# A change to a kernel

A Trainium2 kernel in Tile. Each change is traced through the code before it is run; then its result is given, and at the end why.

## The inputs

From the reference program:

~~~python
kernel_name = 'mk_decoder_postln_d2_seqx_r4_b2a90a'
~~~

The reference program's inputs, by name, type and shape:

~~~text
x: float32 [4, 512, 256]
ctx_1024: float32 [4, 64, 256]
mask_Bx1xSxS2_bf0: bool [4, 1, 512, 64]
L0_attn_W_qkv: float32 [256, 768]
L0_attn_b_qkv: float32 [768]
L0_attn_W_out: float32 [256, 256]
L0_attn_b_out: float32 [256]
L0_xattn_Wq: float32 [256, 256]
L0_xattn_bq: float32 [256]
L0_xattn_Wk: float32 [256, 256]
L0_xattn_bk: float32 [256]
L0_xattn_Wv: float32 [256, 256]
L0_xattn_bv: float32 [256]
L0_xattn_Wo: float32 [256, 256]
L0_xattn_bo: float32 [256]
L0_ffn_routing_W: float32 [8, 256]
L0_ffn_expert_bias: float32 [8]
L0_ffn_sW1: float32 [256, 128]
L0_ffn_sb1: float32 [128]
L0_ffn_sW2: float32 [128, 256]
L0_ffn_sb2: float32 [256]
L0_ffn_rW1: float32 [8, 256, 128]
L0_ffn_rb1: float32 [8, 128]
L0_ffn_rW2: float32 [8, 128, 256]
L0_ffn_rb2: float32 [8, 256]
L1_attn_W: float32 [768, 256]
L1_attn_b: float32 [768]
L1_xattn_q_w: float32 [256, 256]
L1_xattn_q_b: float32 [256]
L1_xattn_k_w: float32 [256, 256]
L1_xattn_k_b: float32 [256]
L1_xattn_v_w: float32 [256, 256]
L1_xattn_v_b: float32 [256]
L1_xattn_o_w: float32 [256, 256]
L1_xattn_o_b: float32 [256]
L1_ffn_w_router: float32 [256, 8]
L1_ffn_w1: float32 [8, 256, 512]
L1_ffn_w3: float32 [8, 256, 512]
L1_ffn_w2: float32 [8, 512, 256]
L1_ffn_sw1: float32 [256, 512]
L1_ffn_sw3: float32 [256, 512]
L1_ffn_sw2: float32 [512, 256]
~~~

## The kernel

This version passes the check below. Parts that the changes do not touch are left out, as marked.

~~~python
from contextlib import ExitStack
from itertools import cycle
import concourse.bass as bass
import concourse.tile as tile
from concourse import mybir
from concourse._compat import with_exitstack
from concourse.masks import make_identity
F32 = mybir.dt.float32
F32R = mybir.dt.float32r
BF16 = mybir.dt.bfloat16
U8 = mybir.dt.uint8
I32 = mybir.dt.int32
AF = mybir.ActivationFunctionType
ALU = mybir.AluOpType
AX = mybir.AxisListType
P = 128
B, S, D, H, DH = 4, 512, 256, 16, 16
SC = 64
NT = S // P
E0, H0 = 8, 128
E1, H1 = 8, 512
WIN = 64
EPS = 1e-5
NEG = -1e30
X0 = 0.45
LAG, WLEN = 0.2, (1.0, 1.0, 1.0, 0.6)
TP, WT = 1.05, (2.3, 3.3, 4.3, 5.3)
EL, DOWN, MT, ML = 1.0, 4, 0.0, 1.0
SH = ((0, 4.3, 0.5), (1, 5.3, 0.6))
ALIAS = {"x": "t"}
JT = (2 * B * S + E1 * (P - 1)) // P
STOP = None
@with_exitstack
def decoder_kernel(ctx: ExitStack, tc: tile.TileContext, a: dict, out: bass.AP):
    nc = tc.nc
    def bc(ap, axis, n):
        ap = ap.unsqueeze(axis)
        shape = list(ap.shape)
        shape[axis] = n
        return ap.to_broadcast(shape)
    cpool = ctx.enter_context(tc.tile_pool(name="const", bufs=1))
    act = ctx.enter_context(tc.tile_pool(name="acts", bufs=1))
    small = ctx.enter_context(tc.tile_pool(name="small", bufs=3))
    dram = ctx.enter_context(tc.tile_pool(name="dram", bufs=1, space=bass.MemoryType.DRAM))
    ps = {}
    def psum(name, **n_banks):
        if ps:
            ps["stack"].close()
        ps.update(n=n_banks, stack=ExitStack())
        ps["pool"] = ps["stack"].enter_context(
            tc.tile_pool(name=name, bufs=1, space=bass.MemoryType.PSUM, reuse_waits="tile")
        )
    def bank(name, dt=F32, tag="t"):
        tag = ALIAS.get(tag, tag) if "o" in ps["n"] else tag
        return ps["pool"].tile([P, 512], dt, tag=tag, name=name, bufs=ps["n"][tag])
    def banks(name, dt=F32):
        return ps["pool"].tile([P, 2, 512], dt, tag="s", name=name, bufs=ps["n"]["s"])
    ctx.callback(lambda: ps["stack"].close())
    psum("ps1", s=2, t=3, o=1)
    def load(name, pool=None, tag=None):
        t = (pool or cpool).tile(list(a[name].shape), F32, tag=tag or name, name=name + "_sb")
        nc.sync.dma_start(out=t, in_=a[name])
        return t
    def load_rows(name, pool=None, tag=None):
        t = (pool or cpool).tile(
            [P, a[name].shape[-1]], F32, tag=tag or name, name=name + "_sb"
        )
        nc.sync.dma_start(out=t, in_=a[name].partition_broadcast(P))
        return t
    def fl(ap):
        n = len(ap.shape) - 1
        if n == 1:
            return ap
        names = " ".join(f"a{i}" for i in range(n))
        return ap.rearrange(f"p {names} -> p ({names})")
    def slot(pool, tag, n, name):
        return pool.tile([P, 2, n], F32R, tag=tag, name=name)
    def staging(pool, tag, bufs):
        return lambda name: pool.tile([P, 1024], F32, tag=tag, name=name, bufs=bufs)
    def quarters(t):
        parts = cycle(t[:, i * 1024 : (i + 1) * 1024] for i in range(4))
        return lambda name: next(parts)
    def load_split(name, room, stage, off=0, eng="act"):
        shape = list(a[name].shape)
        n = 1
        for k in shape[1:]:
            n *= k
        src = a[name]
        if len(shape) > 2:
            names = " ".join(f"a{i}" for i in range(len(shape) - 1))
            src = src.rearrange(f"p {names} -> p ({names})")
        for o in range(0, n, 1024):
            m = min(1024, n - o)
            f = stage(f"{name}_f{o}")[:, :m]
            nc.sync.dma_start(out=f, in_=src[:, o : o + m])
            hi, lo = (room[:, i, off + o : off + o + m] for i in range(2))
            if eng == "act":
                nc.scalar.copy(hi, f)
            else:
                nc.vector.tensor_copy(hi, f)
            (nc.gpsimd if eng == "pool" else nc.vector).tensor_tensor(
                out=lo, in0=f, in1=hi.bitcast(F32), op=ALU.subtract
            )
        parts = [room[:, i, off : off + n] for i in range(2)]
        if len(shape) == 3:
            return tuple(v.rearrange("p (a b) -> p a b", a=shape[1]) for v in parts)
        if len(shape) == 4:
            return tuple(
                v.rearrange("p (a b c) -> p a b c", a=shape[1], b=shape[2]) for v in parts
            )
        return tuple(parts)
    def split(pool, shape, src, tag, name, bufs=2):
        hi = pool.tile(shape, F32R, tag=tag + "h", name=name + "h", bufs=bufs)
        lo = pool.tile(shape, F32R, tag=tag + "l", name=name + "l", bufs=bufs)
        nc.scalar.copy(hi, src)
        nc.vector.tensor_tensor(out=lo, in0=src, in1=hi.bitcast(F32), op=ALU.subtract)
        return hi, lo
    def mm3(o, terms, start=True, stop=True):
        n = len(terms)
        for i, ((lh, ll), (rh, rl)) in enumerate(terms):
            nc.tensor.matmul(o, lhsT=lh, rhs=rh, start=start and i == 0, stop=False)
            nc.tensor.matmul(o, lhsT=lh, rhs=rl, start=False, stop=False)
            nc.tensor.matmul(o, lhsT=ll, rhs=rh, start=False, stop=stop and i == n - 1)
    def part(hl, f):
        return f(hl[0]), f(hl[1])
    xs = [act.tile([P, NT, D], F32, tag=f"x{b}", name=f"x{b}") for b in range(B)]
    ident = cpool.tile([P, P], F32, tag="ident", name="ident")
    make_identity(nc, ident)
    ident_r = cpool.tile([P, P], F32R, tag="identr", name="identr")
    nc.vector.tensor_copy(ident_r, ident)
    ident_b = cpool.tile([P, P], BF16, tag="identb", name="identb")
    nc.vector.tensor_copy(ident_b, ident)
    tmp = xs[3][:, 0, :P]
    nc.gpsimd.memset(tmp, 0.0)
    nc.gpsimd.affine_select(
# ... lines 136 to 138 left out
    causal = cpool.tile([P, P], BF16, tag="causal", name="causal")
    nc.vector.tensor_copy(causal, tmp)
    wtmp = xs[3][:, 1, :SC]
    nc.gpsimd.memset(wtmp, 0.0)
    nc.gpsimd.affine_select(
# ... lines 144 to 150 left out
    window = cpool.tile([P, 1, SC], BF16, tag="window", name="window")
    nc.vector.tensor_copy(window[:, 0], wtmp)
    zero_b = cpool.tile([P, P], BF16, tag="zerob", name="zerob")
    nc.vector.memset(zero_b, 0.0)
    own = cpool.tile([P, 8], F32, tag="own", name="own")
# ... lines 156 to 164 left out
    tri = cpool.tile([P, 8, 8], F32, tag="tri", name="tri")
# ... lines 166 to 170 left out
    powc = cpool.tile([P, 2, 32], F32, tag="powc", name="powc")
    nc.gpsimd.memset(powc[:, 0], -0.5)
    nc.gpsimd.memset(powc[:, 1], 0.5)
    def transposed(b, pool, bias=None, q0=0, nq=NT, bufs=1, tag="t", name="x"):
        n = nq * P
        hi = pool.tile([P, 2, n], F32R, tag=f"{name}Th", name=f"{name}T{b}{q0}h", bufs=bufs)
        lo = pool.tile([P, 2, n], F32R, tag=f"{name}Tl", name=f"{name}T{b}{q0}l", bufs=bufs)
        per = min(2, 4 // nq)
        for c0 in range(0, 2, per):
            tp = bank(f"tp{name}{b}{q0}{c0}", tag=tag)
            cs = slice(c0, c0 + per)
            for c in range(c0, c0 + per):
                for q in range(nq):
                    o = (c - c0) * n + q * P
                    nc.tensor.transpose(
                        tp[:, o : o + P], xs[b][:, q0 + q, c * P : (c + 1) * P], ident
                    )
            tv = tp[:, : per * n].rearrange("p (c t) -> p c t", c=per)
# ... lines 189 to 192 left out
        if bias is not None:
            x = xs[b][:, q0 : q0 + max(nq, 2)] if nq > 1 else xs[b]
            nc.gpsimd.tensor_tensor(out=x, in0=x, in1=bc(bias, 1, x.shape[1]), op=ALU.add)
        return hi, lo
    def layernorm(b, y, final=False, name="", qs=range(NT)):
        name = f"{name}{b}{qs[0]}"
        mv = small.tile([P, NT, 2], F32, tag="mv", name=f"mv{name}")
        for q in qs:
            st = small.tile([P, 6], F32, tag="st", name=f"st{name}{q}")
            nc.vector.bn_stats(out=st, in_=y[:, q])
            nc.vector.bn_aggr(out=mv[:, q, :], in_=st)
        rs = small.tile([P, NT], F32, tag="rs", name=f"rs{name}")
        s = slice(qs[0], qs[-1] + 1)
        nc.vector.tensor_scalar_add(rs[:, s], mv[:, s, 1], EPS)
        nc.gpsimd.tensor_tensor(out=rs[:, s], in0=rs[:, s], in1=powc[:, 0, s], op=ALU.pow)
        for q in qs:
            nc.vector.tensor_scalar(
                out=xs[b][:, q], in0=y[:, q], scalar1=mv[:, q, 0:1], scalar2=rs[:, q : q + 1],
                op0=ALU.subtract, op1=ALU.mult,
            )
            if final:
                t = b * NT + q
                nc.sync.dma_start(out=out[t * P : (t + 1) * P, :], in_=xs[b][:, q])
    def residual(b, y):
        x = fl(xs[b]).rearrange("p (n k) -> p n k", n=2)
        nc.vector.tensor_tensor(out=x, in0=y, in1=x, op=ALU.add)
    def quarter(y, q):
        return y[:, q // 2, (q % 2) * D : (q % 2 + 1) * D]
    def top2(lg, n, name):
        g = w["gk"].tile([P, n, 8, 8], F32, tag="tk_g", name=f"tg{name}", bufs=1)
        e = w["gk"].tile([P, n, 8, 8], F32, tag="tk_e", name=f"te{name}", bufs=1)
        other, mine = bc(lg, 2, 8), bc(lg, 3, 8)
        nc.vector.tensor_tensor(out=g, in0=other, in1=mine, op=ALU.is_gt)
        nc.vector.tensor_tensor(out=e, in0=other, in1=mine, op=ALU.is_equal)
        nc.vector.tensor_tensor(out=e, in0=e, in1=bc(tri, 1, n), op=ALU.mult)
        nc.vector.tensor_add(g, g, e)
        m = small.tile([P, n, 8], F32, tag="tk_m", name=f"tm{name}", bufs=1)
        nc.vector.tensor_reduce(out=m, in_=g, op=ALU.add, axis=AX.X)
        nc.vector.tensor_scalar(out=m, in0=m, scalar1=2.0, scalar2=None, op0=ALU.is_lt)
        return m
    def router(b, xT, wr, name):
        p = bank(f"lg{name}{b}", tag="h")
        mm3(
            p[:8],
            [(part(wr, lambda v: v[:, kc, :]), part(xT, lambda v: v[:, kc, :])) for kc in range(2)],
        )
        t = w["gk"].tile([P, S], F32, tag="lgT", name=f"lgT{name}{b}")
        nc.scalar.copy(t[:8], p[:8])
        p = bank(f"lt{name}{b}", tag="h")
        for q in range(NT):
            nc.tensor.transpose(p[:, q * 8 : (q + 1) * 8], t[:8, q * P : (q + 1) * P], ident[:8, :8])
        return p[:, : NT * 8].rearrange("p (q e) -> p q e", q=NT)
    def run(g):
        for _ in g:
            pass
    def emit(*items):
        events, seen = [], set()
        for k, (t0, t1, g, n, *_) in enumerate(items):
            for i in range(n):
                events.append((t0 + (t1 - t0) * i / n, k, i + 1 == n))
        for t, k, last in sorted(events):
            g = items[k][2]
            if len(items[k]) > 4 and k not in seen:
                close(items[k][4])
            seen.add(k)
            next(g, None)
            if last:
                run(g)
    def self_attention(pool, early, wts, prepare):
        wqkv, bqkv, wout, bout = wts
        st = []
        for n in range(2):
            t = early.tile([P, 8, 2, 64], F32R, tag=f"st{n}", name=f"st{n}", bufs=1)
            nc.gpsimd.memset(t.bitcast(F32), 0.0)
            if n:
                nc.gpsimd.memset(t[:, :, :, 32:34].bitcast(F32), 1.0)
            st.append(t)
        nms = []
        for i in range(2):
            nm = pool.tile([P, NT, 2, 64], F32R, tag=f"nm{i}", name=f"nm{i}", bufs=1)
            nc.gpsimd.memset(nm.bitcast(F32), 0.0)
            nms.append(nm)
        VW = DH + 1
        vas = []
        for i in range(2):
            va = pool.tile([P, 16, (NT - 1) * VW + 32], F32, tag=f"va{i}", name=f"va{i}", bufs=1)
            nc.gpsimd.memset(va, 0.0)
            for q in range(NT):
                nc.gpsimd.memset(va[:, :, q * VW + DH], 1.0)
            vas.append(va)
        scale = (2 * D) ** -0.5
        def project(b, pr, res):
            toks = slice(2 * pr * P, 2 * (pr + 1) * P)
            xf = early.tile([P, 2, 2 * P], F32, tag="xf", name=f"xf{b}{pr}")
            nc.sync.dma_start(out=xf, in_=a["xT"][:, b, :, toks])
            xT = split(early, [P, 2, 2 * P], xf, "x0", f"x0{b}{pr}", bufs=1)
            if pr == 0:
                nc.sync.dma_start(
                    out=xs[b], in_=a["x"][b * S : (b + 1) * S].rearrange("(q p) d -> p q d", p=P)
                )
            yield
            vst = early.tile([P, 2, D], F32, tag="vst", name=f"vst{b}{pr}", bufs=1)
            fs = []
            pb = bank(f"pv{b}{pr}")
            for i in range(2):
# ... lines 298 to 310 left out
                f = early.tile([P, 2, H, DH], F32, tag="qkf", name=f"qkf{b}{pr}{i}", bufs=2)
                nc.vector.tensor_tensor(out=fl(f), in0=pa, in1=bqkv[:, :512], op=ALU.add)
                fs.append(f)
                yield
            nc.vector.tensor_tensor(
# ... lines 316 to 318 left out
            vd = dram.tile([2 * P, D], F32, tag="vd", name=f"vd{b}{pr}", bufs=2)
# ... lines 320 to 328 left out
            ts = [
                pool.tile([P, P, H], F32R, tag=f"T{n}", name=f"T{n}{b}{pr}", bufs=4)
                for n in range(2)
            ]
            for hc in range(2):
                cs = slice(8 * hc, 8 * hc + 8)
                for n in range(2):
# ... lines 336 to 354 left out
                    yield
            res["qk"].append([fl(t) for t in ts])
            if pr == 0:
                nc.gpsimd.tensor_tensor(out=xs[b], in0=xs[b], in1=bc(bout, 1, NT), op=ALU.add)
        def maxima(b, res, hl, pr):
            qT, kT = res["qk"][pr]
            h0 = hl * S
            m = small.tile([P, NT, 2], F32, tag="m", name=f"m{b}{pr}{hl}", bufs=4)
# ... lines 363 to 398 left out
        def products(b, res, hl, on):
# ... lines 400 to 402 left out
            for kbs in ((0,), (1,), (2, 3)):
# ... lines 404 to 406 left out
                for pr in range(2):
# ... lines 408 to 417 left out
                    pt = pool.tile([P, 2, S], F32, tag="p", name=f"p{b}{hl}{kbs[0]}{pr}", bufs=3)
                    nc.scalar.activation(pt[:, :, :n], sp[:, :, :n], AF.Exp, scale=scale)
                    for kb, o in zip(kbs, offs):
# ... lines 421 to 424 left out
                        )
                    pts.append(pt)
                for kb, o in zip(kbs, offs):
                    for q in range(NT):
# ... lines 429 to 438 left out
        def output(b, on):
            onv = on.rearrange("p (t c) -> p t c", c=H)
            ot = pool.tile([P, NT, H, DH], F32, tag="ot", name=f"ot{b}")
            for cg in range(4):
# ... lines 443 to 446 left out
                rz = small.tile([P, 4, NT], F32, tag="rz", name=f"rz{b}{cg}")
# ... lines 448 to 453 left out
            for q in range(0, NT, 2):
# ... lines 455 to 466 left out
                for i in range(2):
# ... lines 468 to 474 left out
                    )
                x = fl(xs[b][:, q : q + 2])
                nc.vector.tensor_tensor(out=x, in0=yp, in1=x, op=ALU.add)
                layernorm(b, xs[b], name="sa", qs=range(q, q + 2))
                yield
        res = [dict(qk=[]) for _ in range(B)]
        on = [None] * B
        def attend(b, hl):
            if hl == 0:
                on[b] = pool.tile([P, 4 * S], F32, tag="on", name=f"on{b}")
            yield from products(b, res[b], hl, on[b])
        def later(f, *args):
            yield from f(*args)
# ... lines 488 to 492 left out
        for b in range(B):
            for hl in range(4):
                t = b + hl / 4
                items.append((t, t + 0.25, attend(b, hl), 3))
                if t:
                    for pr in range(2):
                        items.append(
                            (t - 0.25, t - 0.01, later(maxima, b, res[b], hl, pr), 3)
                        )
            if b:
                for pr in range(2):
                    items.append(
                        (b - 0.95 + 0.3 * pr, b - 0.6 + 0.3 * pr, project(b, pr, res[b]), 7)
                    )
                items.append((b, b + 0.25, later(lambda b: output(b, on[b]), b - 1), 6))
                if STOP != 0:
                    items.append((b + X0, b + X0 + 0.4, cross_attention(b - 1, 0), 18))
                    items.append((b + X0 + 0.4, b + X0 + 0.8, cross_attention(b - 1, 2), 18))
        emit(*items)
        return output(B - 1, on[B - 1])
    def context_keys(pool, b, c, k, name):
        kd = []
        for n in range(2):
            t = pool.tile([P, 8, SC], F32R, tag=f"kd{n}", name=f"kd{name}{n}{b}{c}")
            nc.gpsimd.tensor_tensor(
                out=t, in0=bc(k[n][:, c, b * SC : (b + 1) * SC].bitcast(F32), 1, 8),
                in1=bc(own, 2, SC), op=ALU.mult,
            )
            kd.append(fl(t))
        return kd
    def context_values(pool, ctxT, wv, bv, name):
        vds = []
        for b in range(B):
            vd = pool.tile([P, 8, 2, DH + 1], F32, tag=f"vd{b}", name=f"vd{name}{b}", bufs=1)
            nc.gpsimd.memset(vd, 0.0)
            vp = bank(f"cv{name}{b}", tag="x")
            for i in range(2):
# ... lines 530 to 544 left out
                )
            vds.append(vd)
        return vds
    def context_attention(pool, b, q0, nq, qT, vd, mask, wo, name):
# ... lines 549 to 552 left out
        sx = pool.tile([P, nq, 80], F32R, tag="sx", name=f"sx{b_}")
        nc.gpsimd.tensor_copy(sx[:, :, :SC], mask)
        oT = [
            pool.tile([P, 2, n], F32R, tag=f"xT{i}", name=f"oT{b_}{i}") for i in ("h", "l")
        ]
        for c in range(2):
            kd = context_keys(pool, b, c, w["k"], b_)
            nb = f"{b_}{c}"
            mx = small.tile([P, nq, 8], F32, tag=f"mx{nq}", name=f"mx{nb}", bufs=2)
# ... lines 562 to 581 left out
            mT = pool.tile([P, n], F32R, tag="mT", name=f"mT{nb}")
            nc.scalar.copy(mT[:80], tp[:80, :n])
            yield
            pT = pool.tile([P, 4, n], F32, tag="pT", name=f"pT{nb}")
# ... lines 586 to 602 left out
            of = pool.tile([P, nq, P], F32, tag="of", name=f"of{nb}")
# ... lines 604 to 612 left out
            z = small.tile([P, 8 * nq], F32, tag=f"z{nq}", name=f"z{nb}")
# ... lines 614 to 628 left out
        for q in range(nq):
# ... lines 630 to 636 left out
            )
        x = fl(xs[b][:, q0 : q0 + nq])
        nc.vector.tensor_tensor(out=x, in0=yp[:, : nq * D], in1=x, op=ALU.add)
        yield
    def cross_attention(b, q0, nq=2):
        pool = w["lw"]
        n = nq * P
        m8 = pool.tile([P, nq, SC], U8, tag="m8", name=f"m8{b}{q0}")
# ... lines 645 to 647 left out
        mask = pool.tile([P, nq, SC], BF16, tag="mask", name=f"mask{b}{q0}")
# ... lines 649 to 651 left out
        qT = [pool.tile([P, 2, n], F32R, tag=f"q{i}", name=f"q{i}{b}{q0}") for i in ("h", "l")]
# ... lines 653 to 670 left out
        yield from context_attention(pool, b, q0, nq, qT, w["vd"][b], mask, w["wo0"], "a")
        layernorm(b, xs[b], name="xa", qs=range(q0, q0 + nq))
        yield
    def moe0(pool, b, w):
# ... lines 675 to 677 left out
        lg = small.tile([P, NT, E0], F32, tag="lg", name=f"lg0{b}")
        nc.vector.tensor_tensor(out=lg, in0=lp, in1=bc(w["br0"], 1, NT), op=ALU.add)
        m = top2(lg, NT, f"a{b}")
        new = lambda n: small.tile([P, NT, E0], F32, tag="sp_" + n, name=f"sp{n}{b}", bufs=1)
# ... lines 682 to 702 left out
        cf = small.tile([P, NT, E0], F32, tag="cf", name=f"cf{b}", bufs=2)
# ... lines 704 to 708 left out
        cs = w["gk"].tile([P, NT, 64], F32R, tag="cs", name=f"cs{b}", bufs=1)
# ... lines 710 to 718 left out
        cT = w["gk"].tile([P, S], F32R, tag="cT", name=f"cT{b}", bufs=1)[:64]
# ... lines 720 to 732 left out
        def down(hT, e_):
            for q in range(NT):
                tok = slice(q * P, (q + 1) * P)
                mm3(
                    quarter(yp, q),
                    [(part(hT, lambda v: v[:, tok]), part(w["w2a"], lambda v: v[:, e_, :]))],
                    start=False, stop=e_ == E0 and q % 2 == 1,
                )
        prev = None
        for e_ in range(E0 + 1):
# ... lines 743 to 750 left out
            hf = pool.tile([P, S], F32, tag="hf", name=f"hf{b}{e_}", bufs=2)
# ... lines 752 to 756 left out
            hi = pool.tile([P, S], F32R, tag="hTh", name=f"hTh{b}{e_}", bufs=2)
            lo = pool.tile([P, S], F32R, tag="hTl", name=f"hTl{b}{e_}", bufs=2)
# ... lines 759 to 767 left out
        residual(b, yp)
        layernorm(b, xs[b], name="m0")
        yield
    def query_softmax_attention(pool, b, w):
# ... lines 772 to 774 left out
        for n in range(2):
            hi = pool.tile([P, 2, S], F32R, tag=f"qk{n}h", name=f"qk{n}h{b}", bufs=1)
            lo = pool.tile([P, 2, S], F32R, tag=f"qk{n}l", name=f"qk{n}l{b}", bufs=1)
            for c in range(2):
# ... lines 779 to 794 left out
                yield
            qk.append((hi, lo))
        qT, kT = qk
        vh = pool.tile([P, NT, D], F32R, tag="v1h", name=f"v1h{b}", bufs=1)
        vl = pool.tile([P, NT, D], F32R, tag="v1l", name=f"v1l{b}", bufs=1)
        pr = pool.tile([P, 2, NT, S], F32R, tag="pr", name=f"pr{b}", bufs=1)
        ph, pl = pr[:, 0], pr[:, 1]
        for j in range(NT):
# ... lines 803 to 811 left out
            v = pool.tile([P, D], F32, tag="v1", name=f"v1{b}{j}", bufs=1)
# ... lines 813 to 821 left out
            mx = small.tile([P, 1], F32, tag="m1", name=f"m1{b}{j}")
            nc.vector.tensor_reduce(out=mx, in_=sp, op=ALU.max, axis=AX.X, negate=True)
            nc.vector.tensor_scalar_mul(mx, mx, 1.0 / D)
            z = small.tile([P, 1], F32, tag="z1", name=f"z1{b}{j}")
            pf = pool.tile([P, S], F32, tag="pf", name=f"pf{b}{j}", bufs=2)
# ... lines 827 to 836 left out
        for q in range(NT):
# ... lines 838 to 845 left out
            )
            nc.vector.tensor_tensor(out=xs[b][:, q], in0=yp[:, :D], in1=xs[b][:, q], op=ALU.add)
            yield
        layernorm(b, xs[b], name="l1")
        yield
    def rotated(pool, p, bias, rope, which, name):
        t = pool.tile([P, 2, H, 2, 8], F32, tag="of", name=f"wx{name}")
        x, u = t[:, 0], t[:, 1]
        nc.vector.tensor_tensor(out=fl(x), in0=p, in1=bias, op=ALU.add)
        w = pool.tile([P, H, 2, 8], F32, tag="mT", name=f"ww{name}")
# ... lines 856 to 872 left out
    def window_attention(b):
# ... lines 874 to 885 left out
        qT = [pool.tile([P, 2, P], F32R, tag=f"q{i}", name=f"wq{i}{b}") for i in ("h", "l")]
# ... lines 887 to 889 left out
        yield from context_attention(pool, b, 0, 1, qT, w["vd"][b], window, w["co"], "b")
        layernorm(b, xs[b], name="wa")
        yield
    def gates(b, xT, w, m_all, cw_all):
        lg = small.tile([P, NT, E1], F32, tag="lg", name=f"lg1{b}")
# ... lines 895 to 898 left out
        mx = small.tile([P, NT], F32, tag="rmx", name=f"rmx{b}")
# ... lines 900 to 907 left out
    def shared_expert(pool, b, xT, w):
# ... lines 909 to 911 left out
        def down(hT, fc):
            for q in range(NT):
                tok = slice(q * P, (q + 1) * P)
                mm3(
                    quarter(yp, q),
                    [(part(hT, lambda v: v[:, tok]), part(w["s2"], lambda v: v[:, fc, :]))],
                    start=False, stop=fc == 3 and q % 2 == 1,
                )
        prev = None
        for fc in range(4):
# ... lines 922 to 931 left out
            sg = pool.tile([P, S], F32, tag="hf", name=f"sg{b}{fc}", bufs=2)
            nc.scalar.activation(sg, h1, AF.Silu)
            nc.vector.tensor_tensor(out=sg, in0=h3, in1=sg, op=ALU.mult)
            hi = pool.tile([P, S], F32R, tag="hTh", name=f"gTh{b}{fc}", bufs=2)
            lo = pool.tile([P, S], F32R, tag="hTl", name=f"gTl{b}{fc}", bufs=2)
# ... lines 937 to 945 left out
        residual(b, yp)
        nc.sync.dma_start(out=rows(acc, b), in_=xs[b])
        yield
    def dispatch(pool, gk, wp, c, m, cw):
        n = B * NT
        keep = ("gs", "src", "dst", "eid")
        new = lambda shape, name, dt=F32: (wp if name in keep else pool).tile(
            [P] + shape, dt, tag="d_" + name, name="d_" + name
# ... lines 954 to 960 left out
        nc.tensor.matmul(pt[:, : n * E1], lhsT=c["before"], rhs=fl(mb), start=True, stop=True)
# ... lines 962 to 971 left out
            out=g, in0=bc(inc[:, n - 1], 2, 16), in1=bc(c["k16"], 1, E1), op=ALU.is_gt
        )
        ct, st, en = new([E1], "ct"), new([E1], "st"), new([E1], "en")
        nc.vector.tensor_reduce(out=ct, in_=g, op=ALU.add, axis=AX.X)
        g8 = new([E1, E1], "g8")
        nc.vector.tensor_tensor(out=g8, in0=bc(ct, 1, E1), in1=tri, op=ALU.mult)
        nc.vector.tensor_reduce(out=st, in_=g8, op=ALU.add, axis=AX.X)
        nc.vector.tensor_tensor(out=en, in0=st, in1=ct, op=ALU.add)
        ge = new([JT, E1], "ge")
        nc.vector.tensor_tensor(
            out=ge, in0=bc(c["j"], 2, E1), in1=bc(en, 1, JT), op=ALU.is_ge
        )
        ef, eid = new([JT], "ef"), new([JT], "eid", I32)
        nc.vector.tensor_reduce(out=ef, in_=ge, op=ALU.add, axis=AX.X)
        nc.vector.tensor_scalar_min(eid, ef, float(E1 - 1))
        pos = new([n, E1], "pos")
        nc.vector.tensor_tensor(out=pos, in0=inc, in1=pre, op=ALU.add)
        nc.vector.tensor_tensor(out=pos, in0=pos, in1=inc0(c, tot, new), op=ALU.subtract)
        nc.vector.tensor_scalar_mul(st, st, float(P))
        nc.vector.tensor_tensor(out=pos, in0=pos, in1=bc(st, 1, n), op=ALU.add)
        ta, tb = new([n, E1], "ta"), new([n, E1], "tb")
        nc.vector.tensor_scalar(
            out=ta, in0=m, scalar1=-8192.0, scalar2=8192.0, op0=ALU.mult, op1=ALU.add
        )
        nc.vector.tensor_tensor(out=ta, in0=ta, in1=pos, op=ALU.add)
        nc.vector.tensor_tensor(out=tb, in0=pos, in1=m, op=ALU.mult)
        ps_ab = new([2, n], "pab")
        nc.vector.tensor_reduce(out=ps_ab[:, 0], in_=ta, op=ALU.min, axis=AX.X)
        nc.vector.tensor_reduce(out=ps_ab[:, 1], in_=tb, op=ALU.max, axis=AX.X)
        vals = new([2, 2, n], "vals")
        for i, t in enumerate((ta, tb)):
            nc.vector.tensor_tensor(out=t, in0=t, in1=bc(ps_ab[:, i], 2, E1), op=ALU.is_equal)
            nc.gpsimd.tensor_tensor(out=t, in0=t, in1=cw, op=ALU.mult)
            nc.vector.tensor_reduce(out=vals[:, 1, i], in_=t, op=ALU.add, axis=AX.X)
            nc.gpsimd.tensor_scalar(
                out=vals[:, 0, i], in0=c["t16"], scalar1=float(P), scalar2=c["lane1"],
                op0=ALU.mult, op1=ALU.add,
            )
        pi, li, ti = new([2, n], "pi", I32), new([2, n], "li", I32), new([2, n], "ti", I32)
        nc.vector.tensor_copy(pi, ps_ab)
        nc.vector.tensor_scalar(out=li, in0=pi, scalar1=P - 1, scalar2=None, op0=ALU.bitwise_and)
        nc.vector.tensor_scalar(
            out=ti, in0=pi, scalar1=7, scalar2=None, op0=ALU.logical_shift_right
        )
        lf, tf = new([2, n], "lf"), new([2, n], "tf")
        nc.vector.tensor_copy(lf, li)
        nc.vector.tensor_copy(tf, ti)
        tab = bank("d_tab")
        for i in range(2):
            for t0 in range(0, n, 8):
                ts = slice(t0, t0 + 8)
                ln = gk.tile([P, 8, P], F32, tag=("gTh", "gTl")[t0 // 8], name=f"d_ln{i}{t0}", bufs=1)
                oh = pool.tile([P, 8, JT], F32, tag="d_oh", name=f"d_oh{i}{t0}", bufs=1)
                rv = pool.tile([P, 8, 2, JT], F32, tag="d_rv", name=f"d_rv{i}{t0}", bufs=2)
                nc.vector.tensor_tensor(
                    out=oh, in0=bc(c["j"], 1, 8), in1=bc(tf[:, i, ts], 2, JT), op=ALU.is_equal
                )
                for v in range(2):
                    nc.gpsimd.tensor_tensor(
                        out=rv[:, :, v], in0=oh, in1=bc(vals[:, v, i, ts], 2, JT), op=ALU.mult
                    )
                nc.vector.tensor_tensor(
                    out=ln, in0=bc(c["l128"], 1, 8), in1=bc(lf[:, i, ts], 2, P), op=ALU.is_equal
                )
                for u in range(8):
                    nc.tensor.matmul(
                        tab[:, : 2 * JT], lhsT=ln[:, u], rhs=fl(rv[:, u]),
                        start=i + t0 + u == 0, stop=(i, t0, u) == (1, n - 8, 7),
                    )
        tv = new([2, JT], "tv")
        nc.vector.tensor_copy(fl(tv), tab[:, : 2 * JT])
        pd = new([JT], "pd")
        dr, gs = tv[:, 0], new([JT], "gs")
        nc.vector.tensor_copy(gs, tv[:, 1])
        src, dst = new([JT], "src", I32), new([JT], "dst", I32)
        nc.vector.tensor_scalar(
            out=src, in0=dr, scalar1=-1.0, scalar2=0.0, op0=ALU.add, op1=ALU.max
        )
        nc.vector.tensor_scalar(
            out=pd, in0=dr, scalar1=0.0, scalar2=c["spare"], op0=ALU.is_equal, op1=ALU.mult
        )
        nc.vector.scalar_tensor_tensor(
            out=dst, in0=dr, scalar=-1.0, in1=pd, op0=ALU.add, op1=ALU.add
        )
        return src, dst, gs, eid
    def inc0(c, tot, new):
        t = new([B * NT, E1], "tot")
        nc.vector.tensor_copy(t, tot)
        return t
    def expert_tile(pool, j, xd, acc, src, dst, gs, eid, w):
        e = nc.values_load(
            eid[0:1, j : j + 1], engines=[mybir.EngineType.PE], min_val=0, max_val=E1 - 1,
            skip_runtime_bounds_check_because="it is a sum of ones, at most 7 by the minimum",
        )
        own_w = lambda t: t[:, bass.ds(e, 1)]
        xg = pool.tile([P, D], F32, tag="xg", name=f"xg{j}", bufs=3)
        nc.gpsimd.indirect_dma_start(
            out=xg, out_offset=None, in_=xd,
            in_offset=bass.IndirectOffsetOnAxis(ap=src[:, j : j + 1], axis=0),
        )
        tp = bank(f"xt{j}")
        for k in range(2):
            nc.tensor.transpose(tp[:, k * P : (k + 1) * P], xg[:, k * P : (k + 1) * P], ident)
        xt = split(pool, [P, 2, P], tp[:, : 2 * P].rearrange("p (k t) -> p k t", k=2), "xt", f"xt{j}")
        hp = [bank(f"hp{j}{n}", tag="h") for n in range(2)]
        for n in range(2):
            mm3(
                hp[n],
                [
                    (part(xt, lambda v: v[:, k]), part(w[("e1", "e3")[n]][k], lambda v: fl(own_w(v))))
                    for k in range(2)
                ],
            )
        sg = pool.tile([P, H1], F32, tag="esg", name=f"esg{j}", bufs=2)
        nc.scalar.activation(sg, hp[0], AF.Silu)
        nc.vector.tensor_tensor(out=sg, in0=hp[1], in1=sg, op=ALU.mult)
        yield
        ht = bank(f"ht{j}")
        for k in range(4):
            nc.tensor.transpose(ht[:, k * P : (k + 1) * P], sg[:, k * P : (k + 1) * P], ident)
        hT = pool.tile([P, 4, P], F32, tag="ehT", name=f"ehT{j}", bufs=DOWN)
        nc.scalar.copy(fl(hT), ht)
        yield
        yp = bank(f"ey{j}")
        for k in range(4):
            nc.tensor.matmul(
                yp[:, :D], lhsT=hT[:, k], rhs=fl(own_w(w["e2"][k // 2])[:, :, k % 2]),
                start=k == 0, stop=k == 3,
            )
        y = pool.tile([P, D], F32, tag="ye", name=f"ye{j}", bufs=2)
        nc.scalar.activation(y, yp[:, :D], AF.Copy, scale=gs[:, j : j + 1])
        nc.gpsimd.indirect_dma_start(
            out=acc, out_offset=bass.IndirectOffsetOnAxis(ap=dst[:, j : j + 1], axis=0),
            in_=y, in_offset=None, compute_op=ALU.add,
        )
        yield
    def dump():
        for b in range(B):
            nc.sync.dma_start(
                out=out[b * S : (b + 1) * S].rearrange("(q p) d -> p q d", p=P), in_=xs[b]
            )
    w = {}
    stacks = {}
    def open_pool(name, side):
        stacks[name] = ExitStack()
        return stacks[name].enter_context(
            tc.tile_pool(name=name, bufs=1, side=side, reuse_waits="tile")
        )
    def close(*names):
        for name in names:
            stacks.pop(name).close()
    def selectors(pool, stage):
        w["sel"] = pool.tile([P, 4 * P], F32R, tag="sel", name="sel")
        f = stage("sel_f")[:, : 4 * P]
        nc.sync.dma_start(out=f, in_=a["sel"])
        nc.scalar.copy(w["sel"], f)
    def expert_weights(n):
        e8 = lambda pool, tag, n, dt: pool.tile([P, E1, n], dt, tag=tag, name=tag)
        pool = open_pool(f"e{n}", "left")
        if n == 2:
            w["e2"] = [pool.tile([P, E1, 2, D], F32, tag=f"e2{k}", name=f"e2{k}") for k in range(2)]
            for k in range(2):
                for e in range(0, E1, 2):
                    nc.sync.dma_start(out=w["e2"][k][:, e : e + 2], in_=a["g2"][k, :, e : e + 2])
            return
        los = [e8(pool, f"e{n}l{k}", H1, F32R) for k in range(2)]
        for k in range(2):
            for e in range(0, E1, 2):
                nc.sync.dma_start(
                    out=los[k][:, e : e + 2].bitcast(F32), in_=a[f"g{n}"][k, :, e : e + 2]
                )
        yield
        pool = open_pool(f"e{n}h", "left")
        his = [e8(pool, f"e{n}h{k}", H1, F32R) for k in range(2)]
        w[f"e{n}"] = list(zip(his, los))
        for k, (hi, lo) in enumerate(w[f"e{n}"]):
            for e in range(E1):
                nc.scalar.copy(hi[:, e], lo[:, e].bitcast(F32))
                (nc.gpsimd if e % 2 else nc.vector).tensor_tensor(
                    out=lo[:, e], in0=lo[:, e].bitcast(F32), in1=hi[:, e].bitcast(F32), op=ALU.subtract
                )
                if e % 2:
                    yield
    def context_setup(wp, which):
        t = wp.tile([P, 2, 2, D], F32, tag="pT", name=f"ctx{which}")
        ctxT, wk = t[:, 0], t[:, 1]
        wv = wp.tile([P, 2, D], F32, tag="xTh", name=f"cwv{which}")
        rows = wp.tile([P, 2, D], F32, tag="qh", name=f"cb{which}")
        for v, n in ((ctxT, "ctxT"), (wk, ("wk0", "ck")[which]), (wv, ("wv0", "cv")[which])):
            nc.sync.dma_start(out=v, in_=a[n])
        bv, bk = rows[:, 0], rows[:, 1]
        nc.sync.dma_start(out=bv, in_=a[("bv0", "bcv")[which]].partition_broadcast(P))
        kh = wp.tile([P, 2, B * SC], F32R, tag="kh", name=f"kh{which}")
        kl = wp.tile([P, 2, B * SC], F32R, tag="kl", name=f"kl{which}")
# ... lines 1166 to 1197 left out
    def output_biases(pool, stage, f):
        b2 = pool.tile([P, D], F32R, tag="b2", name="b2")
        one = load("first", stage)
        nc.sync.dma_start(out=f[:64, :D], in_=a["b2"])
        h = stage.tile([P, D], F32R, tag="v1", name="b2_h")
# ... lines 1203 to 1213 left out
        return b2
    lw = w["lw"] = open_pool("lw", "left")
    early = open_pool("p1b", "right")
    pool = open_pool("p1a", "right")
    wqkv = load_split("wqkv", slot(early, "wqkv", 1536, "wqkv"), staging(pool, "p", 3))
    bqkv = load_rows("bqkv", early)
    wout = load_split("wout", slot(pool, "wout", 512, "wout"), staging(pool, "p", 3))
    bout = load_rows("bout", early)
    def prepare():
        context_setup(lw, 0)
        for n in ("wq0", "wo0"):
            w[n] = load_split(n, slot(lw, n[:2], 512, n), staging(lw, "pT", 1))
        w["bq0"], w["bo0"] = load("bq0", lw), load_rows("bo0", lw, tag="bo")
        selectors(lw, staging(lw, "pT", 1))
        yield
# ... lines 1229 to 1235 left out
    if STOP == 1:
# ... lines 1237 to 1239 left out
        return dump()
    keep = open_pool("keep", "right")
    mw = open_pool("mw", "right")
    wk = open_pool("wk", "right")
    gk = w["gk"] = open_pool("gk", "right")
    stage = quarters(open_pool("stage", "right").tile([P, 4096], F32, tag="f", name="stage1"))
    w["w1a"] = load_split("w1a", slot(mw, "w1", 2304, "w1a"), stage)
# ... lines 1247 to 1249 left out
    w["b1a"], w["b2"] = load("b1a", gk), output_biases(gk, gk, stage("b2_f"))
    w["sel2"] = gk.tile([P, 9], F32R, tag="sel2", name="sel2")
    f = stage("sel2_f")[:, :9]
    nc.sync.dma_start(out=f, in_=a["sel2"])
    nc.scalar.copy(w["sel2"], f)
    close("stage")
    emit(
        (0.0, 0.5, cross_attention(B - 1, 0), 18), (0.5, 1.0, cross_attention(B - 1, 2), 18),
        (0.0, 1.0, moe0(wk, 0, w), 22),
    )
    close("lw")
    qp = open_pool("qp", "left")
    stage = quarters(qp.tile([P, 4096], F32, tag="pr", name="stage2"))
    w["wqk1"] = load_split("wqk1", slot(qp, "wqk1", 1024, "wqk1"), stage)
    w["wv1"] = load_split("wv1", slot(qp, "wv1", 512, "wv1"), stage)
    w["bqk1"], w["bv1"] = load("bqk1", qp), load_rows("bv1", qp)
    items = [(b, b + 1, moe0(wk, b, w), 22) for b in range(1, B)]
    if STOP == 2:
        emit(*items)
        close("gk", "wk", "mw", "keep", "qp")
        return dump()
    items += [
        (b + 1 + LAG, b + 2 + LAG, query_softmax_attention(qp, b, w), 14) for b in range(B - 1)
    ]
    last = query_softmax_attention(qp, B - 1, w)
    if STOP == 3:
        emit(*items)
        run(last)
        close("gk", "wk", "mw", "keep", "qp")
        return dump()
    ww = w["ww"] = open_pool("ww", "right")
    c = {n: load(n, gk) for n in ("k16", "j", "t16", "lane1", "spare", "l128")}
    m_all = gk.tile([P, B * NT, E1], F32, tag="m_all", name="m_all")
    cw_all = gk.tile([P, B * NT, E1], F32, tag="cw_all", name="cw_all")
    xd = dram.tile([B * S, D], F32, tag="xd", name="xd")
    acc = dram.tile([B * S + P, D], F32, tag="acc", name="acc")
    rows = lambda t, b: t[b * S : (b + 1) * S].rearrange("(q p) d -> p q d", p=P)
    zero = wk.tile([P, S], F32, tag="hf", name="zero", bufs=2)[:, :D]
    nc.gpsimd.memset(zero, 0.0)
    nc.sync.dma_start(out=acc[B * S :], in_=zero)
    def prepare_windows():
        w["bco"], w["bcq"] = load_rows("bco", ww), load_rows("bcq", ww)
        w["rope"] = load("rope", ww)
        stage = staging(ww, "pT", 1)
        selectors(ww, stage)
        context_setup(ww, 1)
        w["cq"] = load_split("cq", slot(ww, "wq", 512, "cq"), stage)
        w["co"] = load_split("co", slot(ww, "wo", 512, "co"), stage)
        w["wr1"] = load_split("wr1", slot(ww, "wr1", 16, "wr1"), stage)
        yield
    def prepare_shared():
        stage = staging(ww, "pT", 1)
        r1, r2 = slot(mw, "w1", 2304, "s13"), slot(mw, "w2", 2304, "s2")
        for n, r, o in (("s1", r1, 0), ("s3", r1, 1024), ("s2", r2, 0)):
            w[n] = load_split(n, r, stage, off=o, eng="pool")
            yield
    def after_attention(b):
        yield from window_attention(b)
        if STOP is None:
            nc.sync.dma_start(out=rows(xd, b), in_=xs[b])
            xT = transposed(b, gk, bufs=1, tag="h", name="g")
            yield
            gates(b, xT, w, m_all, cw_all)
            yield
    def shared(b):
        yield from shared_expert(wk, b, transposed(b, wk, bufs=1, tag="h", name="e"), w)
    items.append((TP, TP + 0.1, prepare_windows(), 1))
    items.append((4.01, 4.02, prepare_shared(), 3))
    items += [(WT[b], WT[b] + WLEN[b], after_attention(b), 17) for b in range(B)]
    items += [(t, t + ln, shared(b), 9) for b, t, ln in SH]
    items.append((B + LAG, B + 1 + LAG, last, 14))
    items.append((B + 1 + LAG, B + 1 + LAG + EL, expert_weights(1), 9, "qp"))
    emit(*items)
    if STOP == 4:
        close("ww", "gk", "wk", "mw", "keep", "e1h", "e1")
        return dump()
    close("ww")
    psum("ps4", s=1, t=4, h=2)
    hk = open_pool("hk", "right")
    bf = hk.tile([P, P], F32, tag="before", name="before_f")
    nc.sync.dma_start(out=bf, in_=a["before"])
    c["before"] = hk.tile([P, P], BF16, tag="beforeb", name="before_b")
    nc.vector.tensor_copy(c["before"], bf)
    c["ones"] = hk.tile([P, P], BF16, tag="onesb", name="ones_b")
    nc.vector.memset(c["ones"], 1.0)
    more = expert_weights(3)
    next(more)
    src, dst, gs, eid = dispatch(hk, gk, keep, c, m_all, cw_all)
    close("hk", "gk")
    emit((MT, MT + ML, more, 8), (0, 1, shared(2), 9), (1, 2, shared(3), 9))
    close("wk", "mw")
    psum("ps5", t=4, h=4)
    run(expert_weights(2))
    tk = open_pool("tk", "right")
    stages = [expert_tile(tk, j, xd, acc, src, dst, gs, eid, w) for j in range(JT)]
    for j in range(JT + DOWN):
        for d in (0, 1, DOWN):
            if 0 <= j - d < JT:
                next(stages[j - d])
    for b in range(B):
        nc.sync.dma_start(out=xs[b], in_=rows(acc, b))
        layernorm(b, xs[b], final=True, name="fin")
    close("tk", "keep", "e2", "e3h", "e3", "e1h", "e1")
def _layouts(i):
    import numpy as np
    i = {k: np.asarray(v) for k, v in i.items()}
    f = np.float32
    def rows(w):
        return w.reshape(2, P, -1).transpose(1, 0, 2)
    o = {}
    x = i["x"].reshape(B * S, D)
    o["x"] = x
    o["xT"] = x.reshape(B, S, 2, P).transpose(3, 0, 2, 1)
    n = "L0_attn_"
    o["wqkv"] = i[n + "W_qkv"].reshape(2, P, H, 3, DH).transpose(1, 0, 3, 2, 4).reshape(P, 2, 3 * D)
    o["bqkv"] = i[n + "b_qkv"].reshape(H, 3, DH).transpose(1, 0, 2).reshape(1, 3 * D)
    o["wout"] = rows(i[n + "W_out"])
    o["bout"] = i[n + "b_out"][None]
    o["ctxT"] = i["ctx_1024"].reshape(B * SC, 2, P).transpose(2, 1, 0)
    o["mask"] = i["mask_Bx1xSxS2_bf0"].reshape(B, S, SC)
    n = "L0_xattn_"
    for c in "qkvo":
        o[f"w{c}0"] = rows(i[f"{n}W{c}"].T)
    for c in "qk":
        o[f"b{c}0"] = i[f"{n}b{c}"].reshape(2, P).T
    for c in "vo":
        o[f"b{c}0"] = i[f"{n}b{c}"][None]
    n = "L0_ffn_"
    o["wr0"] = rows(i[n + "routing_W"].T)
    o["br0"] = i[n + "expert_bias"][None]
    w1 = np.concatenate([i[n + "rW1"], i[n + "sW1"][None]])
    o["w1a"] = w1.reshape(E0 + 1, 2, P, H0).transpose(2, 1, 0, 3)
    o["b1a"] = np.concatenate([i[n + "rb1"], i[n + "sb1"][None]]).T
    o["w2a"] = np.concatenate([i[n + "rW2"], i[n + "sW2"][None]]).transpose(1, 0, 2)
    b2 = np.concatenate([i[n + "rb2"]] * 3 + [i[n + "sb2"][None]] * 2)
    o["b2"] = np.concatenate([b2, np.zeros((64 - len(b2), D), f)])
    first = np.ones((64, 1), f)
    first[16:24] = first[25:26] = 0
    o["first"] = first
    sel, sel2 = np.zeros((P, 4, P), f), np.zeros((P, 9), f)
    for h in range(8):
        cols = slice(h % 2 * SC, (h % 2 + 1) * SC)
        sel[:SC, h // 2, cols] = np.eye(SC)
        sel[[SC + h, SC + 8 + h], h // 2, cols] = 1
    for e in range(E0):
        sel2[[e, E0 + e], e] = 1
    sel2[24:26, E0] = 1
    o["sel"], o["sel2"] = sel.reshape(P, -1), sel2
    w, bias = i["L1_attn_W"].T, i["L1_attn_b"]
    o["wqk1"] = rows(w[:, : 2 * D])
    o["bqk1"] = bias[: 2 * D].reshape(4, P).T
    o["wv1"] = rows(w[:, 2 * D :])
    o["bv1"] = bias[None, 2 * D :]
    n = "L1_xattn_"
    for c in "qkvo":
        o["c" + c] = rows(i[f"{n}{c}_w"].T)
        o["bc" + c] = i[f"{n}{c}_b"][None]
    half = DH // 2
    freqs = (f(1.0) / f(10000.0) ** (np.arange(half, dtype=f) / f(half))).astype(f)
    ang = np.arange(P, dtype=f)[:, None] * freqs[None, :]
    cs = np.stack([np.cos(ang), np.sin(ang)], 1).astype(f)
    o["rope"] = np.stack([cs, np.concatenate([cs[:SC], cs[:SC]])], 1)
    n = "L1_ffn_"
    o["wr1"] = rows(i[n + "w_router"])
    for c in "13":
        o["g" + c] = i[f"{n}w{c}"].reshape(E1, 2, P, H1).transpose(1, 2, 0, 3)
        o["s" + c] = rows(i[f"{n}sw{c}"])
    o["g2"] = i[n + "w2"].reshape(E1, 2, 2, P, D).transpose(1, 3, 0, 2, 4)
    o["s2"] = i[n + "sw2"].reshape(4, P, D).transpose(1, 0, 2)
    lane = np.arange(P, dtype=f)
    row = lambda v: np.broadcast_to(np.asarray(v, f), (P, len(v)))
    o["k16"] = row(np.arange(16) * P)
    o["t16"] = row(np.arange(B * NT))
    o["j"] = row(np.arange(JT))
    o["l128"] = row(lane)
    o["lane1"] = lane[:, None] + 1
    o["spare"] = lane[:, None] + (B * S + 1)
    o["before"] = (lane[:, None] < lane[None, :]).astype(f)
    return {k: np.ascontiguousarray(v) for k, v in o.items()}
def kernel(**inputs):
    import concourse.bacc as bacc
    import numpy as np
    from concourse.bass_utils import run_bass_kernel_spmd
    nc = bacc.Bacc("TRN2", target_bir_lowering=False, num_devices=1)
    arrays, aps = {}, {}
    for name, v in _layouts(inputs).items():
        arrays[f"in_{name}"] = v
        aps[name] = nc.dram_tensor(
            f"in_{name}", v.shape, mybir.dt.from_np(v.dtype), kind="ExternalInput"
        ).ap()
    out = nc.dram_tensor("out_0", (B * S, D), F32, kind="ExternalOutput").ap()
# ... lines 1441 to 1445 left out
~~~

## The check

Each version is built for the chip and then run in the instruction-level simulator with its race detector on. The run must end, and the outputs must be finite and agree with the reference within bounds. A version can fail by a data race, a semaphore race, a deadlock, NaN or inf, wrong values, a read of memory that it has not written, or a refusal by the build. The simulator fills memory that was never written with NaN and refuses most reads of bytes that still belong to an earlier tile. Tile gives a tile its slot at its first write; tiles of one tag take their slots in the order in which the code first writes them, while other ready work may be reordered; a deadlock over slots is found when the kernel is built. The race detector takes semaphore waits and drains, with what follows from them, as order. Queue order serves between TensorE's matmuls and transposes, except in the row-tile case below; on another engine it does not order a compute instruction's write after an earlier compute instruction's read, whatever the distance. It also counts as data races, when nothing orders them, two engines on one PSUM bank and 32-partition quadrant, reads included; two matmuls from different row tiles of one tiling mode into one bank and quadrant; and two Pool instructions in which different Q7 cores both read or both write the same 16 partitions, the cores being counted from each operand's start partition. A wait on an engine's compute instruction covers its earlier compute instructions. Most reads of SBUF or PSUM bytes last written under another tensor's name are refused, padding included.

## Change 1, to the kernel above

~~~diff
--- before.py
+++ after.py
@@ -25,7 +25,8 @@
 X0 = 0.45
 LAG, WLEN = 0.2, (1.0, 1.0, 1.0, 0.6)
 TP, WT = 1.05, (2.3, 3.3, 4.3, 5.3)
-EL, DOWN, MT, ML = 1.0, 4, 0.0, 1.0
+EL, DOWN, MT, ML = 1.0, 4, 0.5, 1.3
+GATHER = 2
 SH = ((0, 4.3, 0.5), (1, 5.3, 0.6))
 ALIAS = {"x": "t"}
 JT = (2 * B * S + E1 * (P - 1)) // P
@@ -1058,17 +1059,19 @@
         t = new([B * NT, E1], "tot")
         nc.vector.tensor_copy(t, tot)
         return t
-    def expert_tile(pool, j, xd, acc, src, dst, gs, eid, w):
+    def expert_tile(tk, xgs, j, xd, acc, src, dst, gs, eid, w):
         e = nc.values_load(
             eid[0:1, j : j + 1], engines=[mybir.EngineType.PE], min_val=0, max_val=E1 - 1,
             skip_runtime_bounds_check_because="it is a sum of ones, at most 7 by the minimum",
         )
         own_w = lambda t: t[:, bass.ds(e, 1)]
-        xg = pool.tile([P, D], F32, tag="xg", name=f"xg{j}", bufs=3)
+        xg = xgs[:, j % NT]
         nc.gpsimd.indirect_dma_start(
             out=xg, out_offset=None, in_=xd,
             in_offset=bass.IndirectOffsetOnAxis(ap=src[:, j : j + 1], axis=0),
         )
+        yield
+        pool = tk[0]
         tp = bank(f"xt{j}")
         for k in range(2):
             nc.tensor.transpose(tp[:, k * P : (k + 1) * P], xg[:, k * P : (k + 1) * P], ident)
@@ -1336,13 +1339,19 @@
     next(more)
     src, dst, gs, eid = dispatch(hk, gk, keep, c, m_all, cw_all)
     close("hk", "gk")
+    tk = []
+    xgs = act.tile([P, NT, D], F32, tag="x0", name="xgs")
+    stages = [expert_tile(tk, xgs, j, xd, acc, src, dst, gs, eid, w) for j in range(JT)]
+    for j in range(GATHER):
+        next(stages[j])
     emit((MT, MT + ML, more, 8), (0, 1, shared(2), 9), (1, 2, shared(3), 9))
     close("wk", "mw")
     psum("ps5", t=4, h=4)
     run(expert_weights(2))
-    tk = open_pool("tk", "right")
-    stages = [expert_tile(tk, j, xd, acc, src, dst, gs, eid, w) for j in range(JT)]
+    tk.append(open_pool("tk", "right"))
     for j in range(JT + DOWN):
+        if GATHER <= j + 2 < JT:
+            next(stages[j + 2])
         for d in (0, 1, DOWN):
             if 0 <= j - d < JT:
                 next(stages[j - d])
~~~

### Trace

1. The hunks in order.
   - Constants: `MT, ML` go from 0.0, 1.0 to 0.5, 1.3, and `GATHER = 2` is new.
   - `expert_tile`: takes `tk, xgs` instead of `pool`. The gather target changes from tag `xg` (bufs=3) in pool `tk` to `xgs[:, j % NT]`. A `yield` follows the gather, and then `pool = tk[0]`.
   - Main body: `tk = []`; `xgs` is a tile [P, 4, 256] F32 of pool `act`, tag `x0`, bufs=1. The stages are made earlier, and the first two are advanced before the `emit` of `shared(2)` and `shared(3)`.
   - Main loop: `tk.append(open_pool(...))`, and each trip advances stage `j + 2` first.

2. Generator counts. JT = (2*4*512 + 8*127)//128 = 5112//128 = 39. `expert_tile` now has four yields: after the gather, after `sg`, after `hT`, and after the scatter.
   - Stage 0: primed before the emit; trip 0 (d=0) gives hp and sg, trip 1 (d=1) gives ht, trip 4 (d=4) gives the down product and scatter. That is four `next` calls.
   - Stage 2: trip 0 runs `next(stages[2])` since 2 <= 2 < 39; trips 2, 3 and 6 do the rest.
   - Stage 20: gather on trip 18, then 20, 21, 24.
   - Stage 38: gather on trip 36, then 38, 39, 42. On trip 37, j + 2 = 39 fails the bound.
   Each stage gets exactly four calls, so none raises StopIteration. `pool = tk[0]` first runs on trip 0, after the append. This closes.

3. Schedule of `more`. After `next(more)` has issued the low loads, the second part yields for odd `e`: 4 per k, 8 in all, and the item count is 8. Events run at 0.5 + 1.3*i/8, the last at 1.6375, and `last` drains the generator. `e3h` opens at 0.5 on the left side, while the right-side pools `wk` and `mw` close after the emit. The close order at the end is unchanged. This closes.

4. Operands of the early gathers. `src` and `eid` are names in `keep = ("gs", "src", "dst", "eid")`, so they sit in pool `wp`, which is `keep`, and survive `close("hk", "gk")`. `xd` is written by `nc.sync.dma_start(out=rows(xd, b), in_=xs[b])` in `after_attention(b)` for all four b, before dispatch. The gather reads `xd` only, so later writes to `acc` by `shared(2)` and `shared(3)` do not touch it. The indirect DMA is still issued from GpSimd, as the Trainium skill's DMA page wants for indirect transfers, and the destination is 128 partitions of 1 KiB contiguous. The operand is legal.

5. Quarters of `xgs`. Would gather j + 2 overwrite data still in use? Trip 10 writes quarter 12 % 4 = 0, last used by stage 8, whose transposes of `xg` were issued on trip 8. Quarters 2 and 3 hold stages 10 and 11. The write after read on quarter 0 is a tracked dependency of one tile, for which Tile adds the semaphore. Trip 0 writes quarter 2, and primed quarters 0 and 1 are untouched. This closes.

6. Values held. `e` is loaded at the gather and used for `hp` and for the down product. Live stages on a middle trip grow from five (j-4..j) to seven (j-4..j+2). The printed code does not show a register limit, and nothing here makes this a failure. Space: tag `xg` (3 KiB) leaves `tk`, and `xgs` is 4*256*4 = 4 KiB in a tag already of that size, since `xs[0]` is [P, NT, D] too. No growth.

7. The slot of tag `x0`. `xs = [act.tile([P, NT, D], F32, tag=f"x{b}", name=f"x{b}") for b in range(B)]` makes `xs[0]` the first tile of `x0`, and `act` has `bufs=1`. So `xgs` and `xs[0]` share one slot, and `xgs` gets it at its first write, the gather of stage 0. That write must wait until `xs[0]` is released, and a release depends on every access to `xs[0]`. Is `xs[0]` dead by then?
   - `shared(0)` runs at 4.3 in the earlier emit, and its `nc.sync.dma_start(out=rows(acc, b), in_=xs[b])` reads `xs[0]`. That precedes the gather.
   - `shared(2)` and `shared(3)` use `xs[2]` and `xs[3]`.
   - The tail, unchanged by the diff, runs `for b in range(B): nc.sync.dma_start(out=xs[b], in_=rows(acc, b))` and then `layernorm(b, xs[b], final=True, name="fin")`. For b = 0 it writes the old handle `xs[0]`, reads it in `bn_stats`, rewrites it and stores it to `out`.
   So `xs[0]` is not dead. Its last accessors are at the very end of the kernel.

8. Following the wait round.
   - Gather 0 into `xgs` waits for the release of `xs[0]`.
   - That release waits for the final load of `xs[0]`, its layernorm and its output DMAs.
   - The final load reads `rows(acc, 0)`, and `acc` is written by every scatter: `nc.gpsimd.indirect_dma_start(out=acc, ..., in_=y, ..., compute_op=ALU.add)`. The target rows are dynamic, so the read of `acc` depends on those writes.
   - The scatter of stage 0 reads `y`, from `yp`, from `hT`, from `sg`, from `hp`, from `xt`, from the transpose of `xg = xgs[:, 0]`, which is what gather 0 writes.
   The ring closes on itself. Reordering ready work does not help, as gather 0 never becomes ready and no member of the ring can go ahead without it.

9. Could the final load count as a fresh claim by `xs[0]`, so that the two tiles alternate? `xs[0]` is one tile with one first write, in `project(0, 0, ...)`, and one release after all its accesses. The loop makes no new tile for x0. Had the slot gone to `xgs` regardless, the outcome would have been an access through a stale tile. With releases formed from all accessors, the slot wait blocks first, and it is met while the kernel is built.

10. Remaining places. PSUM pools: transposes into `bank(f"xt{j}")` still happen after `psum("ps5", t=4, h=4)`, since the new yield sits before them. The hidden lines of `shared_expert` and `dispatch` cannot remove the printed final accesses to `xs[0]`.

11. Weighing. Counts, quarter rotation, operand placement and space hold. The one fault is `tag="x0"` for `xgs` while `xs[0]` is used again in the tail: a cyclic slot wait on every schedule, expected to be reported by the build as a deadlock. A stale-tile refusal is the distant second.

Verdict before the run: it deadlocks (chance of passing: 3 in 100).

### Result

The version deadlocked.

~~~text
DeadlockException: Deadlock detected!
Tile xgs_8951 (needed by I-8957, InstDMACopy from kernel.py::1069) is waiting for a slot of tag 'x0' of pool 'acts' (bufs=1); all of that tag's slots are held by x0_69.
If the tiles on a line above must be live at the same time, raise bufs= for their tag or give some of them another tag.
  line 1450, in kernel: with tile.TileContext(nc, schedule_with_timeline_sim=True) as tc:
~~~

## Trying a fix

Steps 7 and 8 found this: `xgs_8951`, first written by I-8957, the gather at line 1069, needs the one `x0` slot (bufs=1) of `acts` that `x0_69`, which is `xs[0]`, holds until the tail. Using `xs[0]` itself as the buffer removes the claim without more space.

~~~diff
--- before.py
+++ after.py
@@ -1341,5 +1341,5 @@
     close("hk", "gk")
     tk = []
-    xgs = act.tile([P, NT, D], F32, tag="x0", name="xgs")
+    xgs = xs[0]
     stages = [expert_tile(tk, xgs, j, xd, acc, src, dst, gs, eid, w) for j in range(JT)]
     for j in range(GATHER):
~~~

With no second tile of `x0` there is no slot to wait for. Shape and dtype match; gathers wait for earlier readers of `xs[0]`, including the `shared(0)` store, and the final load waits for the last transposes as ordinary tracked accesses. Space does not grow. Remaining risks are seven live expert registers and a semaphore or data race that the build failure hid; both seem small. Chance of passing: 87 in 100.

The patched version passed the check.

The pass confirms that dropping the second claim on the slot clears the deadlock, and it shows no further fault in the simulator; the patched version was not run on a chip. The patch cures the fault: the gathers reuse `xs[0]` after its earlier readers. It gives up only the separate tile; the early gathers and the later `e3h` schedule stay. The remedies that the message names, a second buffer or another tag, would also remove this slot wait, for 4 KiB more per partition if the space is there; neither was tried.

## Why change 1 failed

With `bufs=1` for a tag, a later tile of that tag gets the slot only when every access to the earlier tile is done, wherever in the program that access stands. Here the tail's accesses to `xs[0]` descended from the very gathers that waited. Before the change each gather wrote tag `xg` in pool `tk`, so `xs[0]` could keep its slot to the end.

On a chip. The build stops while the instructions are being ordered, so no program exists and nothing reaches a chip.

The trace in hindsight. The forecast was right, and for the real cause: steps 7 and 8 decided it. The result settles step 9's doubt: the slot wait is met in the build.

To carry over. When a new tile takes a tag whose slots are all held, search to the end of the kernel for uses of the tiles that hold them, and check whether a slot can come free without work that depends, by data or otherwise, on the new tile.
